# Reworked start-up of the fused attention and three-convolution kernel: input loads, mask constants, weight preparation, clearing of buffers and the first pipeline step

A Trainium2 kernel in raw Bass, reviewed for correctness before it was run.

## The reference

~~~python
import numpy as np
import jax
import jax.numpy as jnp
def _softmax(x, axis=-1):
    return jax.nn.softmax(x, axis=axis)
def _gelu(x):
    return jax.nn.gelu(x, approximate=True)
def _silu(x):
    return jax.nn.silu(x)
def _sigmoid(x):
    return jax.nn.sigmoid(x)
def _layernorm(x, axis=-1, eps=1e-5):
    m = jnp.mean(x, axis=axis, keepdims=True)
    v = jnp.var(x, axis=axis, keepdims=True)
    return (x - m) / jnp.sqrt(v + eps)
def _scatter_add(tgt, idx, src, axis=0):
    return tgt.at[idx].add(src)
def _segment_sum(src, seg, n):
    return jax.ops.segment_sum(src, seg, n)
kernel_name = 'mk_conv_seq_d1_conv_nhwc64_566d78'
def setup_inputs(seed: int = 0):
    np.random.seed(seed)
    _w = jnp.asarray
    def _rec_inputs():
        import jax
        import jax.numpy as jnp
        _gk = jax.random.key(seed)
        x = 7.22e-05 + 1 * jax.random.normal(jax.random.fold_in(_gk, 1), (8, 128, 128, 64), jnp.float32)
        return x
    x = _rec_inputs()
    def _L0_conv_setup():
        import jax, jax.numpy as jnp
        import numpy as np
        KR = 3
        def _neighborhood(x):
            B, H, W, C = x.shape
            xp = jnp.pad(x, ((0, 0), (1, 1), (1, 1), (0, 0)))
            views = [xp[:, 1 + i:1 + i + H, 1 + j:1 + j + W, :] for i in (-1, 0, 1) for j in (-1, 0, 1)]
            return jnp.stack(views, axis=3)
        def _conv(x, w, b):
            return jax.lax.conv_general_dilated(x, w, window_strides=(1, 1), padding='SAME', dimension_numbers=('NHWC', 'HWIO', 'NHWC')) + b
        key = jax.random.key(seed)
        ks = jax.random.split(key, 10)
        B, H, W, D = (8, 128, 128, 64)
        g = lambda k, shape, fan: jax.random.normal(k, shape, jnp.float32) * np.float32(1.0 / np.sqrt(fan))
        return {'x': jax.random.normal(ks[0], (B, H, W, D), jnp.float32), 'Q_P': g(ks[1], (D, D), D), 'K_P': g(ks[2], (D, D), D), 'V_P': g(ks[3], (D, D), D), 'ff1_kernel': g(ks[4], (3, 3, D, D), 9 * D), 'ff1_bias': jax.random.normal(ks[5], (D,), jnp.float32) * 0.01, 'ff2_kernel': g(ks[6], (3, 3, D, 2 * D), 9 * D), 'ff2_bias': jax.random.normal(ks[7], (2 * D,), jnp.float32) * 0.01, 'ff3_kernel': g(ks[8], (3, 3, 2 * D, D), 9 * 2 * D), 'ff3_bias': jax.random.normal(ks[9], (D,), jnp.float32) * 0.01}
    _L0_conv_all = _L0_conv_setup()
    _L0_conv_in = {k: v for k, v in _L0_conv_all.items() if k in ('Q_P', 'K_P', 'V_P', 'ff1_kernel', 'ff1_bias', 'ff2_kernel', 'ff2_bias', 'ff3_kernel', 'ff3_bias', )}
    del _L0_conv_all
    return {
        "x": x,
        "L0_conv_Q_P": _L0_conv_in["Q_P"],
        "L0_conv_K_P": _L0_conv_in["K_P"],
        "L0_conv_V_P": _L0_conv_in["V_P"],
        "L0_conv_ff1_kernel": _L0_conv_in["ff1_kernel"],
        "L0_conv_ff1_bias": _L0_conv_in["ff1_bias"],
        "L0_conv_ff2_kernel": _L0_conv_in["ff2_kernel"],
        "L0_conv_ff2_bias": _L0_conv_in["ff2_bias"],
        "L0_conv_ff3_kernel": _L0_conv_in["ff3_kernel"],
        "L0_conv_ff3_bias": _L0_conv_in["ff3_bias"],
    }
def reference(x, L0_conv_Q_P, L0_conv_K_P, L0_conv_V_P, L0_conv_ff1_kernel, L0_conv_ff1_bias, L0_conv_ff2_kernel, L0_conv_ff2_bias, L0_conv_ff3_kernel, L0_conv_ff3_bias):
    import jax
    import jax.numpy as jnp
    def _L0_conv_ref(x, Q_P, K_P, V_P, ff1_kernel, ff1_bias, ff2_kernel, ff2_bias, ff3_kernel, ff3_bias):
        import jax, jax.numpy as jnp
        import numpy as np
        KR = 3
        def _neighborhood(x):
            B, H, W, C = x.shape
            xp = jnp.pad(x, ((0, 0), (1, 1), (1, 1), (0, 0)))
            views = [xp[:, 1 + i:1 + i + H, 1 + j:1 + j + W, :] for i in (-1, 0, 1) for j in (-1, 0, 1)]
            return jnp.stack(views, axis=3)
        def _conv(x, w, b):
            return jax.lax.conv_general_dilated(x, w, window_strides=(1, 1), padding='SAME', dimension_numbers=('NHWC', 'HWIO', 'NHWC')) + b
        B, H, W, D = x.shape
        stk = _neighborhood(x)
        mask = _neighborhood(jnp.ones((B, H, W, 1), x.dtype))
        mask = mask[..., 0]
        q = jnp.einsum('bhwd,de->bhwe', x, Q_P)
        k = jnp.einsum('bhwkd,de->bhwke', stk, K_P)
        v = jnp.einsum('bhwkd,de->bhwke', stk, V_P)
        scores = jnp.einsum('bhwke,bhwe->bhwk', k, q) * mask
        alpha = jax.nn.softmax(scores, axis=-1)
        attn = jnp.einsum('bhwk,bhwke->bhwe', alpha, v)
        t = x + attn
        t_in = t
        t = jax.nn.relu(_conv(t, ff1_kernel, ff1_bias))
        t = jax.nn.relu(_conv(t, ff2_kernel, ff2_bias))
        t = jax.nn.relu(_conv(t, ff3_kernel, ff3_bias))
        return t_in + t
    def _gn(v, G=32, eps=1e-5):
        B_, H_, W_, C_ = v.shape
        g = v.reshape(B_, H_, W_, G, C_ // G)
        m = jnp.mean(g, axis=(1, 2, 4), keepdims=True)
        s = jnp.var(g, axis=(1, 2, 4), keepdims=True)
        return ((g - m) / jnp.sqrt(s + eps)).reshape(v.shape)
    def _ln_c(v, eps=1e-6):
        m = jnp.mean(v, axis=-1, keepdims=True)
        s = jnp.var(v, axis=-1, keepdims=True)
        return (v - m) / jnp.sqrt(s + eps)
    def _ln_t(v, eps=1e-5):
        m = jnp.mean(v, axis=-1, keepdims=True)
        s = jnp.var(v, axis=-1, keepdims=True)
        return (v - m) / jnp.sqrt(s + eps)
    def _to_tokens(v):
        B_, H_, W_, C_ = v.shape
        return v.reshape(B_, H_ * W_, C_)
    def _from_tokens(t, like):
        return t.reshape(like.shape)
    x = _L0_conv_ref(x, L0_conv_Q_P, L0_conv_K_P, L0_conv_V_P, L0_conv_ff1_kernel, L0_conv_ff1_bias, L0_conv_ff2_kernel, L0_conv_ff2_bias, L0_conv_ff3_kernel, L0_conv_ff3_bias)
    return x
_drawn_inputs = setup_inputs
def setup_inputs(seed=0):
    import zlib
    import numpy as np
    out = dict(_drawn_inputs(seed))
    spreads = {}
    factors = {'L0_conv_ff1_bias': 21.716, 'L0_conv_ff2_bias': 8.0, 'L0_conv_ff3_bias': 8.0}
    for name, (base, spread) in spreads.items():
        noise = np.random.default_rng([zlib.crc32(name.encode()), seed]).standard_normal(out[name].shape)
        drawn = base * np.exp(spread * noise) if base else spread * noise
        out[name] = jnp.asarray(drawn.astype(out[name].dtype))
    for name, factor in factors.items():
        out[name] = (out[name] * factor).astype(out[name].dtype)
    return out
~~~

## The kernel before

This version passed the check below.

Parts that the change does not touch are left out, as marked.

~~~python
from contextlib import ExitStack
import concourse.bass as bass
from concourse import mybir
import numpy as np
F32 = mybir.dt.float32
F32R = mybir.dt.float32r
BF16 = mybir.dt.bfloat16
ALU = mybir.AluOpType
ACT = mybir.ActivationFunctionType
AX_X = mybir.AxisListType.X
IMAGES, H, W, C = 8, 128, 128, 64
PAIRS = IMAGES // 2
BAND = 8
BANDS = H // BAND
STEPS = BANDS + 1
ALL_STEPS = PAIRS * STEPS
PATCH = 8
HALO = PATCH + 2
KEYS = HALO * HALO
PATCHES = W // PATCH
GROUP = 4
GROUPS = PATCHES // GROUP
HALF = PATCHES // 2
WP = W + 2
WT = W // 2
RP = BAND // 2
RUN = PAIRS * BANDS
LOADS = RUN + 1
FINAL = RUN + 1
FIRST = 0
DRAIN, LAST = BANDS, BANDS + 1
NEG = -3.0e38
FULL = slice(0, 128)
LOWER, UPPER = slice(0, C), slice(C, 128)
STREAMS = (2, 1, 0, 3)
PARTS = (slice(1, 3), slice(0, 4, 3))
CONV1, CONV3, ODD, EVEN = range(4)
FILLS = 12
ACT_READS, DVE_READS, RELUS = 5, 9, 3
# ... lines 40 to 43 left out
V, MIX, ASK = 1, 2, 3
# ... lines 45 to 54 left out
def build(nc, x_bands, x_keys, qt2, kt, vbd, w1, w2, w3, b1, b2, b3, window, eye, eye16, out):
    with ExitStack() as ctx:
        def sb(name, shape, dt):
            return ctx.enter_context(nc.sbuf_tensor(name, shape, dt))
        def pb(name, shape):
            return ctx.enter_context(nc.psum_tensor(name, shape, F32))
        def sem(name):
            return ctx.enter_context(nc.semaphore(name))
# ... lines 63 to 104 left out
        for t, lo in ((deven, 1), (dodd, 2)):
            flat = t[:, lo:lo + RP].rearrange("c s m i w -> c (s m i w)")
            xc_of.append(flat[:, 0:HALO * WP].rearrange("c (r w) -> c r w", w=WP))
            xs_of.append(flat[:, HALO * WP:HALO * WP + BAND * W // 2].rearrange("c (r w) -> c r w", w=W // 2))
        d_new = {CONV1: du, ODD: dodd[:, 2:RP + 2], EVEN: deven[:, 1:RP + 1]}
        at = 0
        raws = []
        for slots in (2, 2, 4, 4):
            n = slots * 3 * 128
            raws.append(work[:, at:at + n].rearrange("c (s t n) -> c s t n", s=slots, t=3))
            at += n
        half1 = work[:, at:at + 512].rearrange("c (i s n) -> c i s n", i=2, s=2)
        half2, half3 = (work[:, at + n:at + n + 512].rearrange("c (s n) -> c s n", s=4) for n in (512, 1024))
        w2_mid = dodd[:].rearrange("c s m i w -> c (s m i w)")[:, 0:1024].rearrange("c (m s n) -> c m s n", m=2, s=4)
        conv_banks = pb("conv_banks", [128, 4, 512])
        side_banks = pb("side_banks", [128, 4, 512])
        near_banks, far_banks = side_banks[:, 0:2], side_banks[:, 2:4]
        r_banks, first_banks = conv_banks[:, 2:4], conv_banks[:, 0:2]
        score_banks = (far_banks, near_banks)
        def conv2_bank(which, j):
            return conv_banks[:, bank_of(which, j)] if j < 2 else side_banks[:, 2 * (which == EVEN) + j % 2]
        const_in = sem("const_in")
        w1_in = sem("w1_in")
        w2_in = sem("w2_in")
        w3_in = sem("w3_in")
        w1_stage = [sem(f"w1{i}_stage") for i in range(2)]
        w2_stage = sem("w2_stage")
        w3_stage = sem("w3_stage")
        w1_ready = sem("w1_ready")
        w2_ready = sem("w2_ready")
        w3_ready = sem("w3_ready")
        zeroed = sem("zeroed")
        pool_zeroed = sem("pool_zeroed")
        qk_done = sem("qk_done")
        qk_ready = sem("qk_ready")
        xc_in = sem("xc_in")
        xk_in = sem("xk_in")
        xr_in = sem("xr_in")
        early_in = [sem(f"early{b}_in") for b in (1, 2)]
        first_xk_in = sem("first_xk_in")
        qk_in = sem("qk_in")
# ... lines 146 to 178 left out
        def schedule(eng, step):
# ... lines 180 to 190 left out
            for n, att in enumerate((ASK, MIX, V, 0)):
                G = RUN - 4 + n
# ... lines 193 to 224 left out
        def split_weights(engine, wait, raw, wh, wl, mid, stage):
# ... lines 226 to 232 left out
            return last
        def whole_weights(engine, wait, raw, wf, half, stage):
            g0, g1, g2 = (raw[:, :, t] for t in range(3))
            engine.tensor_tensor(half, g0, g2, ALU.add).then_inc(stage, 1)
# ... lines 237 to 244 left out
        def _(sp):
            def load_xc(b, xc=xc, xc_in=xc_in):
                sp.dma_start(xc[:], x_bands[b]).then_inc(xc_in, 16)
            def load_xs(b, xs=xs, xs_in=xs_in):
                for rows, image in ((LOWER, UPPER), (UPPER, LOWER)):
                    sp.dma_start(xs[rows], x_bands[b][image, 1:1 + BAND, 1 + W // 2:1 + W]).then_inc(xs_in, 16)
            def load_xk(b, xk=xk, xk_in=xk_in):
                sp.dma_start(xk[:], x_keys[b]).then_inc(xk_in, 16)
            def load_xr(b):
                for i in range(2):
                    for odd, rows in ((i, LOWER), (1 - i, UPPER)):
                        sp.dma_start(xr[rows, :, i],
                                     x_bands[b][i * C:i * C + C, 1 + odd:1 + BAND:2, 1:1 + W]).then_inc(xr_in, 16)
            def keep(to, at, par, lo):
                for i, rows, image in ((0, FULL, FULL), (1, LOWER, UPPER), (1, UPPER, LOWER)):
                    sp.dma_start(kept[rows, to, at:at + 2, i],
                                 tf[image, par, lo:lo + 2, i, 1:1 + W]).then_inc(carried, 16)
            def keep_first(to, par):
                keep(to, 2, par, 0)
            def keep_last(to, par):
                keep(to, 0, par, 2)
            load_xc(0)
            load_xs(0)
            sp.dma_start(raws[0], w1).then_inc(w1_in, 16)
            for rows, other in ((LOWER, UPPER), (UPPER, LOWER)):
                sp.dma_start(raws[1][rows], w1[other]).then_inc(w1_in, 16)
            load_xk(0, first_xk, first_xk_in)
            sp.wait_ge(pool_zeroed, 1)
            load_xs(1, xs_of[1], early_in[0])
            load_xc(1, xc_of[1], early_in[0])
            load_xr(0)
            load_xs(2, xs_of[2], early_in[1])
            load_xc(2, xc_of[2], early_in[1])
            load_xk(1)
            sp.dma_start(raws[2], w2).then_inc(w2_in, 16)
            sp.dma_start(raws[3], w3).then_inc(w3_in, 16)
            sp.wait_ge(scores_done, 8)
            load_xs(3)
            load_xc(3)
            sp.wait_ge(t_ready, 1)
            load_xr(1)
            keep_first(1, 0)
            sp.wait_ge(mixed, 4)
            load_xk(2)
            slots = out.rearrange("c g s i w -> c (g s) i w")
            def store(G, p, k):
                lo, hi = pairs3(k)
                sp.wait_ge(out_ready, G + 1)
                first = (G + p) * RP
                if k == 1:
                    to = slots[:, bass.ds(first - RP, 12)].rearrange("c (n s) i w -> c n s i w", s=6)[:, :, 0:2]
                    sp.dma_start(to, sums[CONV3].rearrange("c (n s) i w -> c n s i w", n=2)).then_inc(sent, 16)
                else:
                    sp.dma_start(slots[:, bass.ds(first, hi - lo)], sums[CONV3][:, lo:hi]).then_inc(sent, 16)
            def step(G, p, k, b, par, att):
# ... lines 300 to 311 left out
                sp.wait_ge(tile_done, filled(G, CONV3, 3))
                sp.dma_start(dodd[:, 0:2], dodd[:, RP:RP + 2]).then_inc(v_kept, 16)
                sp.dma_start(deven[:, 0:1], deven[:, RP:RP + 1]).then_inc(v_kept, 16)
                if p is not None:
                    store(G, p, k)
                else:
                    sp.wait_ge(out_ready, G + 1)
                if k != DRAIN:
                    keep_last(k % 2, k % 2)
# ... lines 321 to 337 left out
        def _(pe):
            def await_r(b):
                pe.wait_ge(xc_in, b * 16 - 16)
                pe.wait_ge(xs_in, b * 32 - 32)
            def r_product(b, xc=xc, xs=xs):
                near, far = xc[:, 1:1 + BAND, 1:65], xs[:]
                for n, band, done, swap in ((0, near, r_done[0], False), (1, far, r_done[1], True)):
# ... lines 345 to 416 left out
            def conv3_tile(G, k, j, ahead=None):
                if j == 0:
                    pe.wait_ge(dve_read, middle_read(RUN, EVEN) if G is FINAL else middle_read(G, CONV1, image=0))
                elif j == 1 and G is not FINAL:
                    pe.wait_ge(dve_read, middle_read(G, CONV1))
                elif j == 2 and G is not FINAL:
                    pe.wait_ge(dve_read, outer_read(G, CONV1))
                lo, hi = pairs3(k)
                m, part = STREAMS[j], j // 2
# ... lines 426 to 458 left out
            def begin2(G, k, j, b, att):
                if j == 0:
                    pe.wait_ge(act_read, act_reads(G, CONV3))
                    pe.wait_ge(dve_read, middle_read(G, CONV3))
                    pe.wait_ge(du_high, G * 2 + 1)
                elif j == 1:
                    pe.wait_ge(dve_read, outer_read(G, CONV3))
                elif j == 2:
                    if att == ASK:
# ... lines 468 to 491 left out
                    odd = tap2(k, ODD, j, LOWER, 1, w, d, False, n == 2)
                    even = tap2(k, EVEN, j, UPPER, 0, w, d, False, n == 2)
                odd.then_inc(tile_done, 1)
                even.then_inc(tile_done, 1)
            pe.wait_ge(qk_in, 32)
            nc.tensor.matmul(near_banks[:, 0, 0:C], qt_sb[:], kt_sb[:], start=True, stop=True).then_inc(qk_done, 1)
            pe.wait_ge(qk_ready, 1)
            pe.wait_ge(xc_in, 16)
            pe.wait_ge(xs_in, 32)
            def masked_scores(b):
                for half in range(2):
                    masks(half)
                    scores(b, half, xc_of[b])
            def turns(b):
                for half in range(2):
                    pe.wait_ge(prob_ready, b * 2 + (half + 1))
                    turn(b, half)
            r_product(0)
            pe.wait_ge(const_in, 16 * 7)
            pe.wait_ge(r_ready, 2)
            masked_scores(0)
            pe.wait_ge(early_in[0], 48)
            r_product(1, xc_of[1], xs_of[1])
            turns(0)
            pe.wait_ge(first_xk_in, 16)
            mix(FIRST, 0, first_banks, first_xk)
            mix(FIRST, 1, first_banks, first_xk)
            pe.wait_ge(probt_ready, 2)
            pe.wait_ge(r_ready, 4)
            masked_scores(1)
            pe.wait_ge(y_ready, 2)
            v_product(0, first_banks)
            pe.wait_ge(early_in[1], 48)
            r_product(2, xc_of[2], xs_of[2])
            turns(1)
            pe.wait_ge(probt_ready, 4)
            pe.wait_ge(r_ready, 6)
            masked_scores(2)
            pe.wait_ge(t_ready, 1)
            mix(1, 0, first_banks)
            mix(1, 1, first_banks)
            pe.wait_ge(w1_ready, 1)
            pe.wait_ge(dt_done, 2)
            pe.wait_ge(y_ready, 4)
            await_r(3)
            def await_next(G, b, att):
                if G is not RUN:
                    pe.wait_ge(dve_read, middle_read(G, EVEN))
                    if att:
                        pe.wait_ge(dt_done, b * 2 + 2)
                    else:
                        pe.wait_ge(t_kept, G * 16 + 32)
                    if att == ASK:
                        await_r(b + 3)
            def await_v(G, b, att):
                if att:
                    pe.wait_ge(dve_read, outer_read(G, EVEN, 1))
                    pe.wait_ge(y_ready, b * 2 + 2)
                if att == ASK:
                    pe.wait_ge(r_ready, b * 2 + 6)
            def await_turn(b, half):
                if half == 0:
                    pe.wait_ge(y_ready, b * 2 + 4)
                pe.wait_ge(prob_ready, b * 2 + (half + 5))
            def values_and_scores(b, att):
                if att:
                    v_product(b)
                if att == ASK:
                    masks(0)
                    scores(b + 2, 0)
                    pe.wait_ge(t_ready, b + 1)
                    pe.sem_inc(phase_begun)
                    masks(1)
                    scores(b + 2, 1)
            def first_step(b):
                G, k = FIRST, 0
                r_product(b + 2)
                wholes(k, False, True)
                quarters(k, False, False)
                pe.wait_ge(r_ready, b * 2 + 6)
                wholes(k, True, True)
                quarters(k, True, False)
                pe.wait_ge(w2_ready, 1)
                for _ in range(4):
                    pe.sem_inc(tile_done)
                turns(2)
                pe.wait_ge(probt_ready, 6)
                values_and_scores(b, ASK)
                for j in range(2):
                    begin2(G, k, j, b, ASK)
                    go_on2(G, k, j)
                for j in range(2):
                    end2(G, k, j)
                pe.wait_ge(exp_done, b * GROUPS + (2 * GROUPS + 2))
                mix(b + 1, 0)
# ... lines 587 to 589 left out
                for j in (2, 3):
                    begin2(G, k, j, b, ASK)
                    go_on2(G, k, j)
                pe.wait_ge(w3_ready, 1)
                end2(G, k, 2)
                end2(G, k, 3, lambda: await_next(G, b, ASK))
            def step(G, k, b, att):
# ... lines 597 to 604 left out
                else:
                    quarters(k, False, True)
                    if att:
                        pe.wait_ge(dve_read, outer_read(G, ODD, 1))
                        pe.wait_ge(y_ready, b * 2 + 2)
                        pe.sem_inc(phase_begun)
                        v_product(b)
                    if att == ASK:
                        pe.wait_ge(dve_read, outer_read(G, EVEN, 1))
                        pe.wait_ge(r_ready, b * 2 + 5)
                        pe.sem_inc(phase_begun)
# ... lines 616 to 667 left out
        def _(act):
            def exps(b, g):
                act.wait_ge(max_done, b * 2 + (g // 2 + 1))
                for a in range(GROUP):
                    last = nc.scalar.activation(prob[:, g, a], score_banks[g // 2][:, g % 2, a * KEYS:(a + 1) * KEYS],
# ... lines 673 to 675 left out
            def keep_y(b, half, banks=far_banks):
                act.wait_ge(mixed, b * 2 + (half + 1))
                nc.scalar.copy(y[:, half * HALF:half * HALF + HALF],
                               banks[:, half].rearrange("c (a n) -> c a n", n=C)).then_inc(y_ready, 1)
            def keep_r(b, half):
                act.wait_ge(r_done[half], b * 2 + 2)
                nc.scalar.copy(rq[:, half * HALF:half * HALF + HALF],
                               r_banks[:, half].rearrange("c (a n) -> c a n", n=C)).then_inc(r_ready, 1)
            def keep_turned(b, half):
                act.wait_ge(turned, b * 4 + (2 * half + 2))
                nc.scalar.copy(probt[:, half],
                               score_banks[half][0:KEYS].rearrange("n i (a q) -> n i a q", q=C)).then_inc(probt_ready, 1)
            def keep_u2(G, k, i):
                lo, hi = pairs1(k)
                act.wait_ge(conv1_done, half1_done(G, k, i))
                if i == 0:
                    act.wait_ge(dve_read, middle_read(G, ODD, 1))
                nc.scalar.copy(m2_sb[:, 0, lo:hi, i],
                               conv_banks[:, i, lo * 64:hi * 64].rearrange("c (s w) -> c s w",
                                                                           w=WT)).then_inc(act_read, 1)
            def keep_m2(G, k, which):
                lo, hi = pairs(which, k)
                act.wait_ge(tile_done, filled(G, which, 0))
                if which == CONV3:
                    act.wait_ge(dve_read, middle_read(RUN, EVEN) if G is FINAL else middle_read(G, EVEN, 1))
                else:
                    act.wait_ge(dve_read, middle_read(G, CONV1 if which == ODD else CONV3))
                bank = (conv_banks[:, 0] if which == CONV3 else conv2_bank(which, 0)).rearrange("c (s i w) -> c s i w",
                                                                                                i=2, w=WT)
                nc.scalar.copy(m2_sb[:, which % 2, lo:hi], bank[:, lo:hi]).then_inc(act_read, 1)
            def relu_conv1(G, k):
                act.wait_ge(dve_read, outer_read(G, CONV1))
                act.wait_ge(d_done[CONV1], parts(G, 1, 1))
                lo, hi = pairs1(k)
                to = relued[CONV1]
# ... lines 711 to 715 left out
                    sums1[rows, :, lo:hi], ACT.Relu, bias=bias[rows, 0:1]).then_inc(relu_done, 1)
            def relu_conv2(G, k, which, behind=0):
                act.wait_ge(dve_read, outer_read(G, which, behind))
                act.wait_ge(d_done[which], parts(G, 1, 1 + behind))
                lo, hi = pairs2(k)
                to = relued[which]
                if k == DRAIN and which == EVEN:
                    nc.scalar.copy(to[:, 1, :, 1:1 + W], zeros[:, 0])
                nc.scalar.activation(to[:, lo:hi, :, 1:1 + W], sums[which][:, lo:hi], ACT.Relu,
                                     bias=bias[:, 1:2]).then_inc(relu_done, 1)
            def u_high(G, k, part):
                act.wait_ge(d_done[CONV1], parts(G, part))
                if part == 0:
                    act.wait_ge(u_kept, G * 32 + 32)
                streams, n = PARTS[part], new_slots(CONV1, k)
                nc.scalar.copy(duh[:, 1:n + 1, streams], du[:, 0:n, streams]).then_inc(du_high, 1)
            for dst, src in ((qt_sb, qt2), (kt_sb, kt)):
                act.dma_start(dst[:], src).then_inc(qk_in, 16)
            for dst, src in ((window_sb, window), (eye16_sb, eye16), (eye_sb, eye), (v_sb, vbd)):
                act.dma_start(dst[:], src).then_inc(const_in, 16)
            for i, src in enumerate((b1, b2, b3)):
                act.dma_start(bias[:, i:i + 1], src).then_inc(const_in, 16)
            act.wait_ge(zeroed, 1)
            nc.scalar.copy(expinv[:, 0], expsum[:, 0])
            def halves(keep, b, *banks):
                for half in range(2):
                    keep(b, half, *banks)
            def attend(b):
                for g in range(GROUPS):
                    exps(b, g)
            halves(keep_r, 0)
            attend(0)
            halves(keep_r, 1)
            halves(keep_turned, 0)
            halves(keep_y, 0, first_banks)
            attend(1)
            halves(keep_r, 2)
            halves(keep_turned, 1)
            exps(2, 0)
            exps(2, 1)
            halves(keep_y, 1, first_banks)
            halves(keep_r, 3)
            exps(2, 2)
            exps(2, 3)
            act.wait_ge(pool_zeroed, 1)
            act.wait_ge(const_in, 16 * 7)
            def first_step(G, k, b):
                keep_u2(G, k, 0)
                keep_u2(G, k, 1)
                halves(keep_turned, b + 1)
                relu_conv1(G, k)
                keep_m2(G, k, CONV3)
                u_high(G, k, 0)
                attend(b + 2)
                halves(keep_y, b + 1)
                u_high(G, k, 1)
                halves(keep_turned, b + 2)
                keep_m2(G, k, ODD)
                keep_m2(G, k, EVEN)
            def step(G, p, k, b, par, att):
                if p is None:
                    return first_step(G, k, b)
                if att == ASK:
                    keep_r(b + 2, 0)
                    keep_r(b + 2, 1)
                relu_conv2(G, None, ODD, 1)
                relu_conv2(G, None, EVEN, 1)
                keep_u2(G, k, 0)
                keep_u2(G, k, 1)
                if att == ASK:
# ... lines 786 to 810 left out
        def _(dve):
# ... lines 812 to 816 left out
            def scale(b, half):
                groups = slice(2 * half, 2 * half + 2)
                dve.wait_ge(exp_done, b * GROUPS + (2 * half + 2))
                nc.vector.reciprocal(expinv[:, groups], expsum[:, groups]).then_inc(inv_done, 1)
                dve.wait_ge(inv_done, b * 2 + (half + 1))
                p = prob[:, groups].rearrange("q g a n -> q (g a) n")
                inv = expinv[:, groups].rearrange("q g (a o) -> q (g a) o", o=1).broadcast_to([128, HALF, KEYS])
                nc.vector.tensor_tensor(p, p, inv, ALU.mult).then_inc(prob_ready, 1)
            def add_x(k, b, par, banks=near_banks):
                dve.wait_ge(v_done, b * 4 + 4)
# ... lines 827 to 834 left out
                last.then_inc(t_ready, 1)
            def finish(G, k, b):
                lo, hi = pairs3(k)
                dve.wait_ge(dve_read, outer_read(G, CONV3))
                dve.wait_ge(carried, carries(k, b))
                o = sums[CONV3][:, lo:hi]
                nc.vector.scalar_tensor_tensor(o, o, 0.0, kept[:, k % 2, lo:hi], ALU.max,
                                               ALU.add).then_inc(out_ready, 1)
            def transform(to, src, slots, part, done):
                if part == 0:
                    x1, x2 = (src[:, 0:slots, :, c:c + W - 1:2] for c in (1, 2))
                    nc.vector.tensor_tensor(to[:, 0:slots, 2], x2, x1, ALU.subtract)
                    nc.vector.tensor_tensor(to[:, 0:slots, 1], x1, x2, ALU.add).then_inc(done, 1)
                else:
                    x0, x2 = (src[:, 0:slots, :, c:c + W].rearrange("c s i (w m) -> c m s i w", m=2) for c in (0, 2))
                    outer = to[:, 0:slots, 0:4:3].rearrange("c s m i w -> c m s i w")
                    nc.vector.tensor_tensor(outer, x0, x2, ALU.subtract).then_inc(done, 1)
            def t_inputs(G, b, par, part):
                if part == 0:
# ... lines 854 to 856 left out
                    else:
                        dve.wait_ge(pool_zeroed, 1)
                transform(dt[:, 1:RP + 1], tf[:, par], RP, part, dt_done)
            def u_low(G, k, part):
                dve.wait_ge(du_high, G * 2 + (part + 1))
                streams, n = PARTS[part], new_slots(CONV1, k)
                nc.vector.tensor_tensor(dul[:, 1:n + 1, streams], du[:, 0:n, streams],
                                        duh[:, 1:n + 1, streams].bitcast(F32), ALU.subtract).then_inc(du_low, 1)
            def middle(G, k, which):
                lo, hi = pairs(which, k)
                bank = (conv_banks[:, 1] if which == CONV3 else conv2_bank(which, 1)).rearrange("c (s i w) -> c s i w",
                                                                                                i=2, w=WT)
                m1, m2 = bank[:, lo:hi], m2_sb[:, which % 2, lo:hi]
                left, right = (sums[which][:, lo:hi, :, n::2] for n in range(2))
                dve.wait_ge(act_read, act_reads(G, which))
                dve.wait_ge(tile_done, filled(G, which, 1))
                if which == CONV3:
                    dve.wait_ge(sent, G * 16 + 16)
                if which == CONV3:
                    nc.vector.scalar_tensor_tensor(left, m1, bias[:, 2:3], m2, ALU.add, ALU.add)
                    nc.vector.scalar_tensor_tensor(right, m1, bias[:, 2:3], m2, ALU.add,
                                                   ALU.subtract).then_inc(dve_read, 1)
                else:
                    nc.vector.tensor_tensor(left, m1, m2, ALU.add)
                    nc.vector.tensor_tensor(right, m1, m2, ALU.subtract).then_inc(dve_read, 1)
            def middle1(G, k, i):
                lo, hi = pairs1(k)
                m1 = conv_banks[:, i, 256 + lo * 64:256 + hi * 64].rearrange("c (s w) -> c s w", w=WT)
                m2 = m2_sb[:, 0, lo:hi, i]
                dve.wait_ge(act_read, act_reads(G, CONV1, image=i))
                dve.wait_ge(conv1_done, half1_done(G, k, i))
                nc.vector.tensor_tensor(sums1[:, 0, lo:hi, i], m1, m2, ALU.add)
                nc.vector.tensor_tensor(sums1[:, 1, lo:hi, i], m1, m2, ALU.subtract).then_inc(dve_read, 1)
            def outer1(G, k):
                dve.wait_ge(conv1_done, G * 8 + 8)
                dve.wait_ge(dve_read, middle_read(G, CONV1))
                if k != DRAIN:
                    m03 = conv_banks[:, 2:4].rearrange("c i (s w) -> c s i w", w=WT)
                    both = sums1.rearrange("c n s i w -> c (n s) i w")
                    nc.vector.tensor_tensor(both, m03, both, ALU.add).then_inc(dve_read, 1)
                else:
                    lo, hi = pairs1(k)
                    for n in range(2):
                        m = conv_banks[:, 2:4, n * 256 + lo * 64:n * 256 + hi * 64]
                        last = nc.vector.tensor_tensor(sums1[:, n, lo:hi], m.rearrange("c i (s w) -> c s i w", w=WT),
                                                       sums1[:, n, lo:hi], ALU.add)
                    last.then_inc(dve_read, 1)
            def outer3(G, k):
                lo, hi = pairs3(k)
                dve.wait_ge(tile_done, filled(G, CONV3, 3))
                dve.wait_ge(dve_read, middle_read(G, CONV3))
                for n in range(2):
                    m = conv_banks[:, bank_of(CONV3, 2 + n)].rearrange("c (s i w) -> c s i w", i=2, w=WT)[:, lo:hi]
                    o = sums[CONV3][:, lo:hi, :, n::2]
                    last = nc.vector.tensor_tensor(o, m, o, ALU.add)
                last.then_inc(dve_read, 1)
            def outer(G, k, which, behind=0):
                lo, hi = pairs(which, k)
                m03 = side_banks[:, 2 * (which == EVEN):2 * (which == EVEN) + 2, lo * 128:hi * 128]
                both = sums[which][:, lo:hi].rearrange("c s i (w n) -> c n (s i w)", n=2)
                dve.wait_ge(tile_done, filled(G, which, 3) if not behind else G * FILLS + (fill_of(which, 3) + 1 - FILLS))
                dve.wait_ge(dve_read, middle_read(G, which, behind))
                nc.vector.tensor_tensor(both, m03, both, ALU.add).then_inc(dve_read, 1)
            def inputs(G, k, which, part, behind=0):
                if part == 0:
# ... lines 922 to 925 left out
            for c in (0, WP - 1):
                for t in relued.values():
                    nc.vector.memset(t[:, :, :, c:c + 1], 0.0)
                for i in range(2):
                    nc.vector.memset(tf[:, i, :, :, c:c + 1], 0.0)
            nc.vector.memset(expsum[:], 0.0).then_inc(zeroed, 1)
            dve.wait_ge(qk_done, 1)
            nc.vector.tensor_copy(qk[:], near_banks[:, 0, 0:C]).then_inc(qk_ready, 1)
            def maxima(b):
                max_scores(b, 0)
                max_scores(b, 1)
            def scalings(b):
                scale(b, 0)
                scale(b, 1)
            maxima(0)
            dve.wait_ge(w1_in, 48)
            whole_weights(nc.vector, dve.wait_ge, raws[0], w1f[0], half1[:, 0], w1_stage[0])
            scalings(0)
            whole_weights(nc.vector, dve.wait_ge, raws[1], w1f[1], half1[:, 1], w1_stage[1]).then_inc(w1_ready, 1)
            maxima(1)
            dve.wait_ge(pool_zeroed, 1)
            add_x(None, 0, 0, first_banks)
            for part in range(2):
                t_inputs(None, 0, 0, part)
            scalings(1)
            dve.wait_ge(w2_in, 16)
            combine_weights(nc.vector, dve.wait_ge, raws[2], w2_mid, half2, w2_stage)
            maxima(2)
            split_weights(nc.vector, dve.wait_ge, raws[2], w2h, w2l, w2_mid, w2_stage).then_inc(w2_ready, 1)
            scalings(2)
            def first_step(G, k, b, par):
                middle1(G, k, 0)
                middle1(G, k, 1)
                outer1(G, k)
                dve.wait_ge(w3_ready, 1)
                inputs(G, k, CONV1, 0)
                add_x(k, b, par)
                maxima(b + 2)
                inputs(G, k, CONV1, 1)
                middle(G, k, CONV3)
                outer3(G, k)
                u_low(G, k, 0)
                finish(G, k, b)
                scalings(b + 2)
                t_inputs(G, b, par, 0)
                t_inputs(G, b, par, 1)
                u_low(G, k, 1)
                middle(G, k, ODD)
                middle(G, k, EVEN)
            def step(G, p, k, b, par, att):
                if p is None:
                    return first_step(G, k, b, par)
                outer(G, None, ODD, 1)
                outer(G, None, EVEN, 1)
                if att == ASK:
                    add_x(k, b, par)
                    inputs(G, None, ODD, 0, 1)
                    inputs(G, None, ODD, 1, 1)
                    inputs(G, None, EVEN, 0, 1)
                    middle1(G, k, 0)
                    middle1(G, k, 1)
                    max_scores(b + 2, 0)
                else:
                    inputs(G, None, ODD, 0, 1)
                    inputs(G, None, EVEN, 0, 1)
                    middle1(G, k, 0)
                    middle1(G, k, 1)
                    if att:
                        add_x(k, b, par)
                    inputs(G, None, ODD, 1, 1)
                outer1(G, k)
                if att == ASK:
                    max_scores(b + 2, 1)
                inputs(G, None, EVEN, 1, 1)
                inputs(G, k, CONV1, 0)
                inputs(G, k, CONV1, 1)
                middle(G, k, CONV3)
                if att == ASK:
                    scale(b + 2, 0)
                u_low(G, k, 0)
                if att == ASK:
                    scale(b + 2, 1)
                outer3(G, k)
                u_low(G, k, 1)
                finish(G, k, b)
# ... lines 1011 to 1015 left out
                if k == DRAIN:
                    for which in (ODD, EVEN):
                        outer(G, k, which)
                    for which in (ODD, EVEN):
                        for part in range(2):
                            inputs(G, k, which, part)
            schedule(dve, step)
            middle(FINAL, LAST, CONV3)
            outer3(FINAL, LAST)
            finish(FINAL, LAST, FINAL)
        @block.gpsimd
        def _(pool):
            nc.gpsimd.memset(zeros[:], 0.0)
            nc.gpsimd.memset(zeros16[:], 0.0)
            nc.gpsimd.memset(kept[:, 0], 0.0)
            nc.gpsimd.memset(kept[:, 1, 0:2], 0.0)
            for t in (dt[:, 0:1], duh[:, 0:1].bitcast(F32), dul[:, 0:1].bitcast(F32)):
                nc.gpsimd.memset(t, 0.0)
            for t in (dodd, deven):
                nc.gpsimd.memset(t[:], 0.0)
            for i, (credit, n) in enumerate((
                    (act_read, ACT_READS), (dve_read, DVE_READS), (d_done[CONV1], 2), (d_done[ODD], 2),
                    (d_done[EVEN], 2), (sent, 32), (t_kept, 16), (u_kept, 32), (pool_zeroed, 1))):
                nc.gpsimd.memset(credits[:, i:i + 1], 0.0).then_inc(credit, n)
            pool.wait_ge(w3_in, 16)
            whole_weights(nc.gpsimd, pool.wait_ge, raws[3], w3f, half3, w3_stage).then_inc(w3_ready, 1)
def kernel(**inputs):
    import concourse.bacc as bacc
    from concourse.bass_utils import run_bass_kernel_spmd
    given = {n.removeprefix("L0_conv_"): np.asarray(a) for n, a in inputs.items()}
    f32 = np.float32
    padded = np.zeros((PAIRS, 2, H + 2, WP, C), f32)
    padded[:, :, 1:-1, 1:-1] = given["x"].reshape(2, PAIRS, H, W, C).swapaxes(0, 1)
    x_bands = np.zeros((LOADS, 128, HALO, WP), f32)
    x_keys = np.zeros((LOADS, HALO, HALO, PATCHES, 2, C), f32)
    for n in range(PAIRS * BANDS):
        p, row = n // BANDS, n % BANDS * BAND
        band = padded[p, :, row:row + HALO]
        x_bands[n] = band.transpose(0, 3, 1, 2).reshape(128, HALO, WP)
        for a in range(PATCHES):
            x_keys[n, :, :, a] = band[:, :, a * PATCH:a * PATCH + HALO].transpose(1, 2, 0, 3)
    vbd = np.zeros((128, 128), f32)
    vbd[:C, :C] = vbd[C:, C:] = given["V_P"]
    k1, k2, k3 = (given[f"ff{i}_kernel"] for i in (1, 2, 3))
# ... lines 1060 to 1102 left out
    for name, a in data.items():
        arrays[name] = np.ascontiguousarray(a)
        args.append(nc.dram_tensor(name, a.shape, mybir.dt.from_np(a.dtype), kind="ExternalInput").ap())
    out = nc.dram_tensor("out", (128, ALL_STEPS + 1, RP, 2, W), F32, kind="ExternalOutput").ap()
# ... lines 1107 to 1111 left out
~~~

## The change

The change shortens the prologue. The early bands are loaded into `deven` and `dodd` straight away, without waiting for a GpSimd clear, and the mask constants get their own semaphore so that the first scores start sooner. `r_product(3)` is issued earlier, and the third convolution's weight preparation moves from GpSimd to VectorE. The first step no longer computes a conv3 result that is never stored; plain semaphore increments keep the counts in line, and at DRAIN `middle1` runs ahead of the conv2 transforms.

~~~diff
--- before.py
+++ after.py
@@ -122,8 +122,9 @@
         r_banks, first_banks = conv_banks[:, 2:4], conv_banks[:, 0:2]
         score_banks = (far_banks, near_banks)
         def conv2_bank(which, j):
             return conv_banks[:, bank_of(which, j)] if j < 2 else side_banks[:, 2 * (which == EVEN) + j % 2]
+        mask_in = sem("mask_in")
         const_in = sem("const_in")
         w1_in = sem("w1_in")
         w2_in = sem("w2_in")
         w3_in = sem("w3_in")
@@ -264,20 +265,19 @@
             def keep_last(to, par):
                 keep(to, 0, par, 2)
             load_xc(0)
             load_xs(0)
+            load_xc(1, xc_of[1], early_in[0])
+            load_xs(1, xs_of[1], early_in[0])
             sp.dma_start(raws[0], w1).then_inc(w1_in, 16)
             for rows, other in ((LOWER, UPPER), (UPPER, LOWER)):
                 sp.dma_start(raws[1][rows], w1[other]).then_inc(w1_in, 16)
             load_xk(0, first_xk, first_xk_in)
-            sp.wait_ge(pool_zeroed, 1)
-            load_xs(1, xs_of[1], early_in[0])
-            load_xc(1, xc_of[1], early_in[0])
+            load_xc(2, xc_of[2], early_in[1])
+            load_xs(2, xs_of[2], early_in[1])
             load_xr(0)
-            load_xs(2, xs_of[2], early_in[1])
-            load_xc(2, xc_of[2], early_in[1])
+            sp.dma_start(raws[2], w2).then_inc(w2_in, 16)
             load_xk(1)
-            sp.dma_start(raws[2], w2).then_inc(w2_in, 16)
             sp.dma_start(raws[3], w3).then_inc(w3_in, 16)
             sp.wait_ge(scores_done, 8)
             load_xs(3)
             load_xc(3)
@@ -506,13 +506,14 @@
                 for half in range(2):
                     pe.wait_ge(prob_ready, b * 2 + (half + 1))
                     turn(b, half)
             r_product(0)
-            pe.wait_ge(const_in, 16 * 7)
+            pe.wait_ge(mask_in, 32)
             pe.wait_ge(r_ready, 2)
             masked_scores(0)
             pe.wait_ge(early_in[0], 48)
             r_product(1, xc_of[1], xs_of[1])
+            pe.wait_ge(const_in, 16 * 5)
             turns(0)
             pe.wait_ge(first_xk_in, 16)
             mix(FIRST, 0, first_banks, first_xk)
             mix(FIRST, 1, first_banks, first_xk)
@@ -529,12 +530,13 @@
             masked_scores(2)
             pe.wait_ge(t_ready, 1)
             mix(1, 0, first_banks)
             mix(1, 1, first_banks)
+            await_r(3)
+            r_product(3)
             pe.wait_ge(w1_ready, 1)
             pe.wait_ge(dt_done, 2)
             pe.wait_ge(y_ready, 4)
-            await_r(3)
             def await_next(G, b, att):
                 if G is not RUN:
                     pe.wait_ge(dve_read, middle_read(G, EVEN))
                     if att:
@@ -564,9 +566,8 @@
                     masks(1)
                     scores(b + 2, 1)
             def first_step(b):
                 G, k = FIRST, 0
-                r_product(b + 2)
                 wholes(k, False, True)
                 quarters(k, False, False)
                 pe.wait_ge(r_ready, b * 2 + 6)
                 wholes(k, True, True)
@@ -730,9 +731,11 @@
                 streams, n = PARTS[part], new_slots(CONV1, k)
                 nc.scalar.copy(duh[:, 1:n + 1, streams], du[:, 0:n, streams]).then_inc(du_high, 1)
             for dst, src in ((qt_sb, qt2), (kt_sb, kt)):
                 act.dma_start(dst[:], src).then_inc(qk_in, 16)
-            for dst, src in ((window_sb, window), (eye16_sb, eye16), (eye_sb, eye), (v_sb, vbd)):
+            for dst, src in ((window_sb, window), (eye16_sb, eye16)):
+                act.dma_start(dst[:], src).then_inc(mask_in, 16)
+            for dst, src in ((eye_sb, eye), (v_sb, vbd)):
                 act.dma_start(dst[:], src).then_inc(const_in, 16)
             for i, src in enumerate((b1, b2, b3)):
                 act.dma_start(bias[:, i:i + 1], src).then_inc(const_in, 16)
             act.wait_ge(zeroed, 1)
@@ -757,15 +760,15 @@
             halves(keep_r, 3)
             exps(2, 2)
             exps(2, 3)
             act.wait_ge(pool_zeroed, 1)
-            act.wait_ge(const_in, 16 * 7)
+            act.wait_ge(const_in, 16 * 5)
             def first_step(G, k, b):
                 keep_u2(G, k, 0)
                 keep_u2(G, k, 1)
                 halves(keep_turned, b + 1)
+                act.sem_inc(act_read)
                 relu_conv1(G, k)
-                keep_m2(G, k, CONV3)
                 u_high(G, k, 0)
                 attend(b + 2)
                 halves(keep_y, b + 1)
                 u_high(G, k, 1)
@@ -952,24 +955,25 @@
             combine_weights(nc.vector, dve.wait_ge, raws[2], w2_mid, half2, w2_stage)
             maxima(2)
             split_weights(nc.vector, dve.wait_ge, raws[2], w2h, w2l, w2_mid, w2_stage).then_inc(w2_ready, 1)
             scalings(2)
+            dve.wait_ge(w3_in, 16)
+            whole_weights(nc.vector, dve.wait_ge, raws[3], w3f, half3, w3_stage).then_inc(w3_ready, 1)
             def first_step(G, k, b, par):
                 middle1(G, k, 0)
                 middle1(G, k, 1)
                 outer1(G, k)
-                dve.wait_ge(w3_ready, 1)
+                for _ in range(2):
+                    dve.sem_inc(dve_read)
+                dve.sem_inc(out_ready)
                 inputs(G, k, CONV1, 0)
                 add_x(k, b, par)
+                u_low(G, k, 0)
                 maxima(b + 2)
                 inputs(G, k, CONV1, 1)
-                middle(G, k, CONV3)
-                outer3(G, k)
-                u_low(G, k, 0)
-                finish(G, k, b)
-                scalings(b + 2)
                 t_inputs(G, b, par, 0)
                 t_inputs(G, b, par, 1)
+                scalings(b + 2)
                 u_low(G, k, 1)
                 middle(G, k, ODD)
                 middle(G, k, EVEN)
             def step(G, p, k, b, par, att):
@@ -985,12 +989,16 @@
                     middle1(G, k, 0)
                     middle1(G, k, 1)
                     max_scores(b + 2, 0)
                 else:
+                    if k == DRAIN:
+                        middle1(G, k, 0)
+                        middle1(G, k, 1)
                     inputs(G, None, ODD, 0, 1)
                     inputs(G, None, EVEN, 0, 1)
-                    middle1(G, k, 0)
-                    middle1(G, k, 1)
+                    if k != DRAIN:
+                        middle1(G, k, 0)
+                        middle1(G, k, 1)
                     if att:
                         add_x(k, b, par)
                     inputs(G, None, ODD, 1, 1)
                 outer1(G, k)
@@ -1030,16 +1038,12 @@
             nc.gpsimd.memset(kept[:, 0], 0.0)
             nc.gpsimd.memset(kept[:, 1, 0:2], 0.0)
             for t in (dt[:, 0:1], duh[:, 0:1].bitcast(F32), dul[:, 0:1].bitcast(F32)):
                 nc.gpsimd.memset(t, 0.0)
-            for t in (dodd, deven):
-                nc.gpsimd.memset(t[:], 0.0)
             for i, (credit, n) in enumerate((
                     (act_read, ACT_READS), (dve_read, DVE_READS), (d_done[CONV1], 2), (d_done[ODD], 2),
                     (d_done[EVEN], 2), (sent, 32), (t_kept, 16), (u_kept, 32), (pool_zeroed, 1))):
                 nc.gpsimd.memset(credits[:, i:i + 1], 0.0).then_inc(credit, n)
-            pool.wait_ge(w3_in, 16)
-            whole_weights(nc.gpsimd, pool.wait_ge, raws[3], w3f, half3, w3_stage).then_inc(w3_ready, 1)
 def kernel(**inputs):
     import concourse.bacc as bacc
     from concourse.bass_utils import run_bass_kernel_spmd
     given = {n.removeprefix("L0_conv_"): np.asarray(a) for n, a in inputs.items()}
~~~

## The check

The check is the build for the chip, then a run in the instruction-level simulator with its race detector on. The run must end, and the outputs must be finite and agree with the reference within bounds. The ways it can end:

A. it passes
B. a data race: two accesses to the same memory (SBUF, PSUM or DRAM) that nothing orders, a PSUM bank conflict among them
C. a semaphore race: a wait that different increments can meet, or an increment or clear that is not ordered with a wait and can change what the wait sees
D. deadlock or hang: instructions wait on each other for ever, whether the build finds the cycle, the simulator stops, or the run times out
E. NaN or inf turns up in an output or on the way
F. wrong values: finite, but they differ from the reference by more than the check allows
G. a read of memory that was never written or still holds another tile's data, or an access out of bounds
H. the build refuses the kernel: no space, an operand or instruction that the hardware rules do not allow, or a check of the builder such as low-precision accumulation
I. the chip stops the program with an error

## The review, before the run

**Early buffers and the removed clear (least trusted).** The change deletes `nc.gpsimd.memset(t[:], 0.0)` for `dodd` and `deven`. Their remaining early writers are the loads through `xc_of[1..2]` and `xs_of[1..2]`, and `w2_mid`, which covers `dodd[:, 0:2]`.

- One slot holds 4 streams × 2 images × 64 = 512 floats, so the flat view over RP = 4 slots holds 2048.
- `xc_of` fills HALO*WP = 1300 floats and `xs_of` fills 512 more, 1812 in all. The last 236 floats per partition are now written by nobody.
- That tail lies in `dodd[:, 5]` and `deven[:, 4]`: stream 2 from offset 20, and all of stream 3.

The tail is read. In the first step SP waits for `filled(G, CONV3, 3)`, which PE satisfies with four plain increments. It then runs `sp.dma_start(dodd[:, 0:2], dodd[:, RP:RP + 2])` and `sp.dma_start(deven[:, 0:1], deven[:, RP:RP + 1])`. The shown step body does this for `p is None` as well. No conv2 transform has written these slots yet; `inputs(G, None, ODD, …, 1)` first does so in step 1.

The unwritten floats therefore land in `dodd[:, 1]` and `deven[:, 0]`. At k = 1, conv3's slots 0 and 1 stand for the previous pair's last rows and appear to read exactly these carried slots. For the first pair they are meaningless but are still computed. `store` at k == 1 sends all of `sums[CONV3]`, so they reach group 0, slots 0 and 1 of `out`. The old clear kept that data finite; the simulator's fill is NaN. The kept clear of `kept[:, 1, 0:2]` serves these same rows. Discarding them on the host would not keep NaN out of the matmuls or the `out` tensor.

**Plain increments after engine work (second doubt).** After `outer1`, DVE issues two `dve.sem_inc(dve_read)`. With the credit of 9, `middle1` brings the count to 10 and 11, `outer1` to 12, and these two to 13 and 14. `relu_conv1` waits for 12 and reads `sums1`. The Trainium skill's PSUM page says sequencer semaphore operations can fire while earlier engine work is still in flight. On that model the count reaches 13 before `outer1` ends, and ACT reads `sums1` too early. `act.sem_inc(act_read)` after `keep_u2` has the same shape against `middle1`'s waits for 6 and 7. The earlier `pe.sem_inc(tile_done)` was safe because it preceded every engine increment of that semaphore. Whether the detector separates sequencer from engine completion is not visible here.

**Checked and found safe.**
- `mask_in`: two DMAs give 32. `const_in`: `eye`, `vbd` and three biases give 80. PE waits for 80 before `turns(0)`; ACT waits for it before `first_step`, ahead of any bias use.
- `early_in`: one `xc` and two `xs` DMAs give 48, as waited.
- `r_product(3)` writes `conv_banks[:, 2:4]`. PE already waited for `r_ready` 6, so `keep_r(2)` is done. `await_r(3)` still precedes it.
- conv2's reuse of the conv1 banks: `begin2` also waits for `du_high` 1. That follows `inputs(CONV1, 0)`, hence `outer1`, whatever the plain increments do.
- `kept[:, 0]`: SP's later write follows `out_ready`, and DVE waited for `pool_zeroed` before giving it.
- `w3f`: DVE now prepares it before the first step, and PE keeps its `w3_ready` wait. Later DVE writes come after `outer1`'s wait on a later DVE increment.
- Totals per first step: `act_read` 2 + 1 + 2 = 5. `dve_read` is 3 + 2 + 2, plus two `outer` calls in step 1, which makes 9. `out_ready` is 1.
- Deadlock: `u_low(0)` needs `u_high(0)`, which needs only `inputs(CONV1, 0)` and the `u_kept` credit. `t_inputs` before `scalings(3)` shows no cycle, though SP's `t_kept` lines are hidden.
- DRAIN: moving `middle1` ahead of `inputs` leaves the order of `dve_read` increments unchanged.
- Numerics of the valid rows: unchanged; the NaN columns belong to the discarded slots.

Chances: A 0.18, B 0.10, C 0.20, D 0.04, E 0.35, F 0.03, G 0.08, H 0.01, I 0.01.

Forecast: E

## The result

The version failed with a semaphore race.

~~~text
SemaphoreRace: DVE (I-6922) waits for semaphore $142 act_read >= 6, which can be met by Activation (I-5750) (incremented it to 6) and also by Activation (I-5757) (incremented it to 8): on hardware the wait may pass after either.
~~~

## The repair

A later version passed the same check. Against the failing version:

~~~diff
--- before.py
+++ after.py
@@ -760,20 +760,20 @@
             halves(keep_r, 3)
             exps(2, 2)
             exps(2, 3)
             act.wait_ge(pool_zeroed, 1)
             act.wait_ge(const_in, 16 * 5)
             def first_step(G, k, b):
                 keep_u2(G, k, 0)
                 keep_u2(G, k, 1)
                 halves(keep_turned, b + 1)
+                relu_conv1(G, k)
                 act.sem_inc(act_read)
-                relu_conv1(G, k)
                 u_high(G, k, 0)
                 attend(b + 2)
                 halves(keep_y, b + 1)
                 u_high(G, k, 1)
                 halves(keep_turned, b + 2)
                 keep_m2(G, k, ODD)
                 keep_m2(G, k, EVEN)
             def step(G, p, k, b, par, att):
                 if p is None:
@@ -956,18 +956,19 @@
             maxima(2)
             split_weights(nc.vector, dve.wait_ge, raws[2], w2h, w2l, w2_mid, w2_stage).then_inc(w2_ready, 1)
             scalings(2)
             dve.wait_ge(w3_in, 16)
             whole_weights(nc.vector, dve.wait_ge, raws[3], w3f, half3, w3_stage).then_inc(w3_ready, 1)
             def first_step(G, k, b, par):
                 middle1(G, k, 0)
                 middle1(G, k, 1)
                 outer1(G, k)
+                dve.wait_ge(dve_read, outer_read(G, CONV1))
                 for _ in range(2):
                     dve.sem_inc(dve_read)
                 dve.sem_inc(out_ready)
                 inputs(G, k, CONV1, 0)
                 add_x(k, b, par)
                 u_low(G, k, 0)
                 maxima(b + 2)
                 inputs(G, k, CONV1, 1)
                 t_inputs(G, b, par, 0)
@@ -1033,18 +1034,21 @@
             finish(FINAL, LAST, FINAL)
         @block.gpsimd
         def _(pool):
             nc.gpsimd.memset(zeros[:], 0.0)
             nc.gpsimd.memset(zeros16[:], 0.0)
             nc.gpsimd.memset(kept[:, 0], 0.0)
             nc.gpsimd.memset(kept[:, 1, 0:2], 0.0)
             for t in (dt[:, 0:1], duh[:, 0:1].bitcast(F32), dul[:, 0:1].bitcast(F32)):
                 nc.gpsimd.memset(t, 0.0)
+            for t, lo in ((deven, 1), (dodd, 2)):
+                tail = t[:, lo:lo + RP].rearrange("c s m i w -> c (s m i w)")[:, HALO * WP + BAND * W // 2:]
+                nc.gpsimd.memset(tail, 0.0)
             for i, (credit, n) in enumerate((
                     (act_read, ACT_READS), (dve_read, DVE_READS), (d_done[CONV1], 2), (d_done[ODD], 2),
                     (d_done[EVEN], 2), (sent, 32), (t_kept, 16), (u_kept, 32), (pool_zeroed, 1))):
                 nc.gpsimd.memset(credits[:, i:i + 1], 0.0).then_inc(credit, n)
 def kernel(**inputs):
     import concourse.bacc as bacc
     from concourse.bass_utils import run_bass_kernel_spmd
     given = {n.removeprefix("L0_conv_"): np.asarray(a) for n, a in inputs.items()}
     f32 = np.float32
~~~

## Which parts matter

Each of these was run through the same check:

- only the part of the repair at lines 769 to 770 (from `act.sem_inc(act_read)`) of the failing version: failed with a semaphore race ("SemaphoreRace: Activation (I-5758) waits for semaphore $143 dve_read >= 12, which can be met by DVE (I-6924) (incremented it to 10), DVE (I-6928) (incremented it to 11), DVE (I-6931) (incremented it to 12) and also by DVE (I-6924) (incremented it to 10), DVE (I-6928) (incremented it to 11), DVE (I-6932) (incremented it to 13): on hardware the wait may pass after either.")
- only the part of the repair at lines 965 to 965 (from `for _ in range(2):`) of the failing version: failed with a semaphore race, as before
- only the part of the repair at lines 1042 to 1042 (from `for i, (credit, n) in enumerate((`) of the failing version: failed with a semaphore race, as before
- the repair without its part at lines 769 to 770 (from `act.sem_inc(act_read)`) of the failing version: failed with a semaphore race, as before
- the repair without its part at lines 965 to 965 (from `for _ in range(2):`) of the failing version: failed with a semaphore race ("SemaphoreRace: Activation (I-5758) waits for semaphore $143 dve_read >= 12, which can be met by DVE (I-6924) (incremented it to 10), DVE (I-6928) (incremented it to 11), DVE (I-6931) (incremented it to 12) and also by DVE (I-6924) (incremented it to 10), DVE (I-6928) (incremented it to 11), DVE (I-6932) (incremented it to 13): on hardware the wait may pass after either.")
- the repair without its part at lines 1042 to 1042 (from `for i, (credit, n) in enumerate((`) of the failing version: read memory that it had not written, or went out of bounds ("RuntimeError: Attempt to read data for sbuf tensor dodd (id: 44) accessed memory that's partially uninitialized")

## Why

**The fault.** In the first step ACT replaced `keep_m2(G, k, CONV3)` by a plain `act.sem_inc(act_read)`, placed straight after the two `keep_u2` calls and the `keep_turned` pair. DVE replaced `middle` and `outer3` of conv3 by two `dve.sem_inc(dve_read)`, placed straight after `outer1(G, k)`. The replaced increments were attached to engine instructions by `.then_inc`. The new ones are executed by the sequencer, and nothing makes them wait until the engine work just in front of them, the `keep_u2` copies on ACT and `outer1` on DVE, has completed.

**The message.**
- The GpSimd credit brings `act_read` to 5.
- `keep_u2(G, k, 0)` brings it to 6 (I-5750), and `keep_u2(G, k, 1)` to 7.
- The plain increment brings it to 8 (I-5757). These values hold only in program order.

If the plain increment fires while the copies are in flight, it can itself be the one that lifts 5 to 6. `middle1(G, k, 0)` waits for 6 (I-6922). That wait can therefore pass before `m2_sb[:, 0, lo:hi, 0]` has been written. The `keep_turned` waits between the copies and the increment are on PE's `turned`, which does not report that `keep_u2` has finished.

**The same fault on DVE.** `dve_read` starts from a credit of 9.
- The two `middle1` calls bring it to 10 (I-6924) and 11 (I-6928).
- `outer1` brings it to 12 (I-6931).
- The first plain increment brings it to 13 (I-6932).

`outer1` itself waits for both `middle1` increments, so 10 and 11 are certain. The third increment may be `outer1`'s or the plain one. `relu_conv1` waits for 12 (I-5758) and then reads `sums1`, which `outer1` may still be updating. With only the ACT part of the repair, the run fails with exactly this message.

**What the repair does.** The ACT part puts `act.sem_inc(act_read)` after `relu_conv1(G, k)`. `relu_conv1` first waits for `outer1`'s `dve_read`. `outer1` comes after both `middle1` calls in DVE's order and waits for their results. By then the waits for 6 and 7 have passed, so the plain increment cannot meet them. `relu_conv1`'s read of `sums1` relies on the wait for 12 meaning `outer1`.

The DVE part secures that. `dve.wait_ge(dve_read, outer_read(G, CONV1))` holds the plain increments until `outer1` has completed. Both lines add real ordering and do not merely silence the check. Each was removed on its own: without the ACT part the original race remains, and without the DVE part the `dve_read` race appears.

**The third part is a separate fault.** The change removed the clear of `deven` and `dodd`. Early loads fill 1300 + 512 = 1812 of the 2048 floats in each four-slot view, so 236 per partition stay unwritten. Without the GpSimd memset of `tail`, the run fails with `accessed memory that's partially uninitialized` on `dodd`. It has no part in the race: alone, it leaves the race as before. All three parts are needed to pass.

**Not settled.** The last message does not name the reading instruction. SP's copy of `dodd[:, RP:RP + 2]` in the first step fits, because slot 5 holds the unwritten tail. `deven` is not named by any run.

## On a chip

It can do harm on a chip. The Trainium skill's PSUM page says that sequencer instructions wait only for earlier engine work to be dispatched, so `middle1` could read `m2_sb` before it is written, or `relu_conv1` could read a `sums1` that `outer1` has not finished, giving wrong values. How often the timing would allow it was not run.

## The review in hindsight

The review described the cause and chose another letter. Its second doubt says that `act.sem_inc(act_read)` after `keep_u2` "has the same shape against `middle1`'s waits for 6 and 7", which is the tool's message, and it also found the `dve_read` case that surfaced next.

It held back at "Whether the detector separates sequencer from engine completion is not visible here". That left C at 0.20, although the check's own letter C names a wait that different increments can meet. The code settles the contrast: the copies carry `.then_inc(act_read, 1)`, the new line is a bare `act.sem_inc`, and nothing between them waits on ACT's own completion. The review had already seen why the older `pe.sem_inc(tile_done)` was safe, and these two places lack that property.

Its first doubt was a real fault: the 236 unwritten floats were counted correctly. Yet the run without the tail memset stops at the read of unwritten memory, which is G, so E was the wrong letter for it as well. The simulator objected at a read of `dodd`, so the path on to `out` was not needed.

## What to carry to other kernels

When engine work with an attached increment is replaced by a plain sequencer increment, list every wait on that semaphore that is still open. Ask whether the plain increment could arrive before the attached ones in front of it. Check whether it stands behind a wait that proves those waits have passed, or behind a wait on the completion of the work whose increments come before it, and ask of that wait too which increments can meet it. When a clear is removed because loads now cover the buffer, count the loaded elements against the buffer's size and against every later read.
